# A change to a kernel

A Trainium2 kernel in raw Bass. Each change is traced through the code before it is run; then its result is given, and at the end why.

## The inputs

From the reference program:

~~~python
kernel_name = 'mk_seq_postln_d2_jaxref_r8_5e0c7b'
~~~

The reference program's inputs, by name, type and shape:

~~~text
L0_attn_x: float32 [4, 512, 256]
L0_attn_q_kernel: float32 [256, 256]
L0_attn_k_kernel: float32 [256, 64]
L0_attn_v_kernel: float32 [256, 64]
L0_attn_out_kernel: float32 [256, 256]
L0_ffn_w_gating: float32 [2, 256, 1024]
L0_ffn_w_linear: float32 [1024, 256]
L1_attn_Wq: float32 [256, 1024]
L1_attn_Wk: float32 [256, 1024]
L1_attn_Wv: float32 [256, 2048]
L1_attn_Wg: float32 [256, 2048]
L1_attn_Ws: float32 [256, 1024]
L1_attn_Wo: float32 [2048, 256]
L1_attn_g_norm_weight: float32 [128]
L1_ffn_SU_ug: float32 [256]
L1_ffn_SU_dp: float32 [1024]
L1_ffn_Wscale_ug: float32 [2048]
L1_ffn_Wscale_dp: float32 [256]
L1_ffn_W_up: float32 [1024, 256]
L1_ffn_W_gate: float32 [1024, 256]
L1_ffn_W_down: float32 [256, 1024]
~~~

## The kernel

This version passes the check below. Parts that the changes do not touch are left out, as marked.

~~~python
import numpy as np
import concourse.bass as bass
from concourse import mybir
from contextlib import ExitStack
BATCH, T, C = 4, 512, 256
TOK = 128
NCH = T // TOK
KT = C // 128
HEADS, KV, HD = 16, 4, 16
QK = C + KV * HD
QKV = C + 2 * KV * HD
FF = 1024
FT = FF // 128
H1, DK, DV = 16, 64, 128
PAIRS = H1 // 2
QKS, VG = 3 * 128, 4 * 128
LN_EPS, RMS_EPS, GNORM_EPS = 1e-5, 1e-6, 1e-5
CLAMP = 32.0
def build_program(nc, a, out, stop=4):
    f32, f16, bf16, f8 = mybir.dt.float32, mybir.dt.float16, mybir.dt.bfloat16, mybir.dt.float8e4
    i32, u16 = mybir.dt.int32, mybir.dt.uint16
    MAGIC = 1.5 * 2.0 ** 20
    ALU, ACT, AX = mybir.AluOpType, mybir.ActivationFunctionType, mybir.AxisListType
    ctx = ExitStack()
    with ctx:
        def sb(name, shape, dt=f32):
            return ctx.enter_context(nc.sbuf_tensor(name + "_sb", shape, dt))
        def sem(name):
            return ctx.enter_context(nc.semaphore(name))
        x = sb("x", [128, BATCH, NCH, C])
        ident = sb("ident", [128, 128])
        ident16 = sb("ident16", [128, 128], f16)
        identb = sb("identb", [128, 128], bf16)
        mask = sb("mask", [128, 128])
        half = sb("half", [128, 8])
        had = sb("had", [128, 2, 128])
        w_out1 = sb("w_out1", [128, H1, C])
        gnorm = sb("gnorm", [128, 1])
        xs = sb("xs", [128, NCH, C])
        res = sb("res", [128, NCH, C])
        bn = sb("bn", [128, NCH, 6])
        moments = sb("moments", [128, NCH, 2])
        ln_var = sb("ln_var", [128, NCH])
        ln_rstd = sb("ln_rstd", [128, NCH])
        A_WORDS, B_WORDS = 16384, 25700
        region_a = sb("region_a", [128, A_WORDS])
        region_b = sb("region_b", [128, B_WORDS])
        at = [0]
        def view(words, pattern=None, **kw):
            v = region_b[:, at[0]:at[0] + words]
            at[0] += words
            assert at[0] <= B_WORDS
            return v.rearrange(pattern, **kw) if pattern else v
        q4t = region_a[:, 0:8192].bitcast(f16).rearrange("p (b h t) -> p b h t", b=BATCH, h=8)
        kzt = region_a[:, 8192:16384].bitcast(f16).rearrange("p (b k z t) -> p b k z t", b=BATCH, k=KV, z=2)
        enc_all = view(BATCH * KV * NCH * 64, "p (u c n) -> p u c n", u=BATCH * KV, c=NCH)
# ... lines 57 to 70 left out
        v_now = view(NCH * 32, "p (c d) -> p c d", c=NCH)
# ... lines 72 to 77 left out
        at[0] = prep_at
        probs = view(4 * 2 * T, "p (s z t) -> p s z t", s=4, z=2)
        enc_sb = view(T)
        rden = view(16)
        w_magic = view(2048)
        at[0] = phase2_at
        enc_now = view(NCH * C, "p (c n) -> p c n", c=NCH)
        enc_t = view(KT * T, "p (k t) -> p k t", k=KT)
        x_e4 = view(NCH * C // 4).bitcast(f8)
        x_b16 = view(NCH * C // 2).bitcast(bf16).rearrange("p (c n) -> p c n", c=NCH)
        xt_b16 = view(KT * T // 2).bitcast(bf16).rearrange("p (k t) -> p k t", k=KT)
        gelu_g = view(T).bitcast(bf16).rearrange("p (s t) -> p s t", s=2)
        hid = view(FT * T // 2).bitcast(bf16)
        hid_magic = view(T).bitcast(bf16)
        hid_sum = view(2 * T)
        hid_r = view(FT * T // 2).bitcast(bf16)
        w_all = region_a[:, 0:KT * PAIRS * (QKS + VG)].rearrange("p (k a n) -> p k a n", k=KT, a=PAIRS)
# ... lines 95 to 99 left out
        w_now = view(KT * QKS, "p (k n) -> p k n", k=KT)
# ... lines 101 to 136 left out
        ps = ctx.enter_context(nc.psum_tensor("ps", [128, 8, 512], f32))
        names = """consts_loaded w0_loaded ident_cast
            xt0_loaded qkv_done ssq_done var_done rstd_done v_copied qn_done ropeparts_done rope_done
            hi_done lo_done q4t_placed kz_placed q4t_copied kzt_copied pads_done kz_zeroed
            v_staged scores_done exp_done probs_free enc_copied enc_turned rden_done enc_done
            ff0_loaded w_magic_ready w_sum_ready w_raw_used enc_staged enc0_turned enc0_t_ready out0_done
            res_ready bn_ready moments_ready ln_var_ready ln_rstd_ready ln_ready
            x_e4_ready x_b16_ready xb_turned xt_b16_ready gate0_done up0_done gelu_ready hid_ready
            exp2_ready magic_ready hid_sum_ready hid_r_ready down0_done
            w1_loaded gnorm_folded xs_staged x_turned xt_ready w_staged
            q_done k_done s_done vg_done q_ready k_ready s_clipped e_ready vg_read gate_ready
            a_done a_masked k_turned e_turned ktok_ready etok_ready csum_ready cinv_ready
            dv_done dk_done statek_ready statev_ready ok_done okn_ready ok_turned top_ready shifted_ready
            pv_ready total_ready pv_turned pc_ready b_done b_masked o_done ssq1_ready total2_ready var1_ready
            gain_ready og_ready og_turned ot_ready wo_done
            w2_loaded wu_done wu_scaled wd_done wd_stage x4_staged x4_turned xt4_ready gate1_done up1_done silu_ready
            hid1_ready down1_done out_stored""".split()
        S = {n: sem(n) for n in names}
        (consts_loaded, w0_loaded, ident_cast, xt0_loaded, qkv_done, ssq_done, var_done, rstd_done, v_copied,
         qn_done, ropeparts_done, rope_done, hi_done, lo_done, q4t_placed, kz_placed, q4t_copied, kzt_copied,
         pads_done, kz_zeroed, v_staged, scores_done, exp_done, probs_free, enc_copied, enc_turned, rden_done,
         enc_done, ff0_loaded, w_magic_ready, w_sum_ready, w_raw_used, enc_staged, enc0_turned, enc0_t_ready,
         out0_done, res_ready, bn_ready, moments_ready, ln_var_ready, ln_rstd_ready, ln_ready, x_e4_ready,
         x_b16_ready, xb_turned, xt_b16_ready, gate0_done, up0_done, gelu_ready, hid_ready, exp2_ready,
         magic_ready, hid_sum_ready, hid_r_ready, down0_done, w1_loaded, gnorm_folded, xs_staged, x_turned,
         xt_ready, w_staged, q_done, k_done, s_done, vg_done, q_ready, k_ready, s_clipped, e_ready, vg_read,
         gate_ready, a_done, a_masked, k_turned, e_turned, ktok_ready, etok_ready, csum_ready, cinv_ready,
         dv_done, dk_done, statek_ready, statev_ready, ok_done, okn_ready, ok_turned, top_ready,
         shifted_ready, pv_ready, total_ready, pv_turned, pc_ready, b_done, b_masked, o_done, ssq1_ready,
         total2_ready, var1_ready, gain_ready, og_ready, og_turned, ot_ready, wo_done, w2_loaded, wu_done,
         wu_scaled, wd_done, wd_stage, x4_staged, x4_turned, xt4_ready, gate1_done, up1_done, silu_ready,
         hid1_ready, down1_done, out_stored) = [S[n] for n in names]
        UNITS = BATCH * KV
        PAIRSTEPS = 2 * NCH
        def ln_power(pool, n):
            pool.wait_ge(ln_var_ready, n + 1)
            nc.gpsimd.tensor_tensor(ln_rstd[:, :], ln_var[:, :], half[:, 0:NCH], ALU.pow).then_inc(ln_rstd_ready, 1)
        def layer_norm(dve, n, dst):
            dve.wait_ge(res_ready, n + 1)
            for c in range(NCH):
                last = nc.vector.bn_stats(bn[:, c, :], res[:, c, :])
            last.then_inc(bn_ready, 1)
            dve.wait_ge(bn_ready, n + 1)
            for c in range(NCH):
                last = nc.vector.bn_aggr(moments[:, c, :], bn[:, c, :])
            last.then_inc(moments_ready, 1)
            dve.wait_ge(moments_ready, n + 1)
            nc.vector.tensor_scalar(ln_var[:, :].unsqueeze(2), moments[:, :, 1:2], LN_EPS, None, ALU.add).then_inc(ln_var_ready, 1)
            dve.wait_ge(ln_rstd_ready, n + 1)
            for c in range(NCH):
                last = nc.vector.tensor_scalar(dst[:, c, :], res[:, c, :], moments[:, c, 0:1], ln_rstd[:, c:c + 1],
                                               ALU.subtract, ALU.mult)
            last.then_inc(ln_ready, 1)
        block = ctx.enter_context(nc.Block())
        @block.sync
        def _(sp):
            for dst, src in ((w_qkv, a["w_qkv"]), (ident[:, :], a["ident"]),
                             (cos_t, a["cos"]), (sin_t, a["sin"])):
                sp.dma_start(dst, src).then_inc(w0_loaded, 16)
            with sp.Fori(0, BATCH) as b:
                sp.wait_ge(qkv_done, b * NCH)
                sp.dma_start(xt0, a["x_t"][b]).then_inc(xt0_loaded, 16)
            for dst, src in ((x[:, :, :, :], a["x"]), (mask[:, :], a["mask"]),
                             (w_out0, a["w_out0"]), (had[:, :, :], a["had"])):
                sp.dma_start(dst, src).then_inc(consts_loaded, 16)
            for n in range(3):
                if n:
                    sp.wait_ge(w_raw_used, n)
                sp.dma_start(w_raw, a["w_ff0"][n]).then_inc(ff0_loaded, 16)
            sp.wait_ge(enc_done, UNITS)
            for k in range(KT):
                sp.dma_start(w_all[:, k], a["w_all"][:, k]).then_inc(w1_loaded, 16)
            sp.dma_start(w_out1[:, :, :], a["w_out1"]).then_inc(w1_loaded, 16)
            sp.dma_start(gnorm[:, :], a["gnorm"]).then_inc(w1_loaded, 16)
            if stop == 3:
                sp.wait_ge(ln_ready, 3 * BATCH)
                sp.dma_start(out, x[:, :, :, :]).then_inc(out_stored, 16)
                sp.wait_ge(out_stored, 16)
            sp.wait_ge(wo_done, BATCH)
            for dst, src in ((wu_raw, a["w_ug"]), (wd_raw, a["w_down"]), (su_ug, a["su_ug"]), (su_dp, a["su_dp"]),
                             (ws_ug, a["ws_ug"]), (ws_dp, a["ws_dp"])):
                sp.dma_start(dst, src).then_inc(w2_loaded, 16)
            with sp.Fori(0, BATCH) as b:
                sp.wait_ge(ln_ready, 3 * BATCH + b + 1)
                sp.dma_start(out[:, bass.ds(b, 1)], x[:, bass.ds(b, 1)]).then_inc(out_stored, 16)
            sp.wait_ge(out_stored, 16 * BATCH)
            if stop == 2:
                sp.wait_ge(ln_ready, 2 * BATCH)
                sp.dma_start(out, x[:, :, :, :]).then_inc(out_stored, 16)
                sp.wait_ge(out_stored, 16)
        @block.gpsimd
        def _(pool):
            nc.gpsimd.memset(half[:, :], -0.5)
            nc.gpsimd.memset(v_all[:, :, :, :, 16:17], 1.0)
            nc.gpsimd.memset(v_all[:, :, :, :, 17:32], 0.0)
            nc.gpsimd.memset(kz, 0.0).then_inc(pads_done, 1)
            pool.wait_ge(pads_done, 1)
            nc.gpsimd.memset(v_now, 0.0).then_inc(probs_free, 2)
            pool.wait_ge(probs_free, 2)
            with pool.Fori(0, BATCH) as b:
                pool.wait_ge(var_done, b + 1)
                nc.gpsimd.tensor_tensor(rstd0, var0, half[:, :].rearrange("p (k c) -> p k c", k=2),
                                        ALU.pow).then_inc(rstd_done, 1)
            v_flat = v_all.rearrange("p b k c d -> p (b k) c d")
            with pool.Fori(0, UNITS) as u:
                pool.wait_ge(v_copied, BATCH)
                pool.wait_ge(probs_free, u * NCH + 2)
                nc.gpsimd.tensor_scalar(v_now, v_flat[:, bass.ds(u, 1)].rearrange("p a c d -> p (a c) d"), 1.0, None, ALU.mult).then_inc(v_staged, 1)
            pool.wait_ge(enc_done, UNITS)
            with pool.Fori(0, BATCH) as b:
                pool.wait_ge(enc0_turned, b)
                nc.gpsimd.tensor_scalar(enc_now.rearrange("p c (k n) -> p c k n", k=KV),
                                        enc_all[:, bass.ds(b * KV, KV)].rearrange("p k c n -> p c k n"),
                                        1.0, None, ALU.mult).then_inc(enc_staged, 1)
                for n in range(2):
                    ln_power(pool, b * 2 + n)
            pool.wait_ge(w1_loaded, 4 * 16)
            nc.gpsimd.tensor_scalar(w_out1[:, :, :], w_out1[:, :, :], gnorm[:, :], 0.5, ALU.mult,
                                    ALU.mult).then_inc(gnorm_folded, 1)
            pool.wait_ge(ln_ready, 2 * BATCH)
            nc.gpsimd.memset(qz[0], 0.0)
            nc.gpsimd.memset(qz[1], 0.0)
            nc.gpsimd.memset(pcz, 0.0).then_inc(pads_done, 1)
            with pool.Fori(0, BATCH) as b:
                pool.wait_ge(x_turned, b)
                nc.gpsimd.tensor_scalar(xs[:, :, :], x[:, bass.ds(b, 1)].rearrange("p a c n -> p (a c) n"), 1.0, None,
                                        ALU.mult).then_inc(xs_staged, 1)
                def stage_weights(it, p):
                    pool.wait_ge(s_done, it)
                    nc.gpsimd.tensor_scalar(w_now, w_all[:, :, bass.ds(p, 1), 0:QKS].rearrange("p k a n -> p k (a n)"),
                                            1.0, None, ALU.mult).then_inc(w_staged, 1)
                def gain_power(it):
                    pool.wait_ge(var1_ready, it + 1)
                    nc.gpsimd.tensor_tensor(gain, var1, half[:, :], ALU.pow).then_inc(gain_ready, 1)
                stage_weights(b * PAIRS, 0)
                with pool.Fori(0, PAIRS - 1) as p:
                    stage_weights(b * PAIRS + p + 1, p + 1)
                    gain_power(b * PAIRS + p)
                gain_power(b * PAIRS + (PAIRS - 1))
                ln_power(pool, 2 * BATCH + b)
            with pool.Fori(0, BATCH) as b:
                pool.wait_ge(down1_done, b)
                pool.wait_ge(res_ready, 3 * BATCH + b)
                pool.wait_ge(ln_ready, 3 * BATCH)
                nc.gpsimd.tensor_scalar(xs[:, :, :], x[:, bass.ds(b, 1)].rearrange("p a c n -> p (a c) n"), 1.0, None,
                                        ALU.mult).then_inc(x4_staged, 1)
                ln_power(pool, 3 * BATCH + b)
        @block.scalar
        def _(act):
            act.wait_ge(pads_done, 1)
            with act.Fori(0, BATCH) as b:
                for c in range(NCH):
# ... lines 289 to 316 left out
            with act.Fori(0, BATCH) as b:
                act.wait_ge(enc0_turned, b + 1)
                nc.scalar.copy(enc_t, ps[:, 0:2, :]).then_inc(enc0_t_ready, 1)
                act.wait_ge(xb_turned, b + 1)
                nc.scalar.copy(xt_b16.rearrange("p k t -> p (k t)"), ps[:, 0, :].bitcast(bf16)).then_inc(xt_b16_ready, 1)
                for m in range(FT):
                    act.wait_ge(gate0_done, b * FT + (m + 1))
                    act.wait_ge(hid_ready, b * FT + max(m - 1, 0))
                    nc.scalar.activation(gelu_g[:, m % 2], ps[:, 4 + 2 * (m % 2), :],
                                         ACT.Gelu_apprx_tanh).then_inc(gelu_ready, 1)
            act.wait_ge(pads_done, 2)
            def act_project(it, j):
                for step in act_project_steps(it, j):
                    step()
            def act_project_steps(it, j):
                def queries():
                    act.wait_ge(q_done, it + 1)
                    nc.scalar.activation(qz[j][0:64, 0, :], ps[0:64, 0, :], ACT.Copy, scale=DK ** -0.5)
                    nc.scalar.activation(qz[j][64:128, 1, :], ps[64:128, 0, :], ACT.Copy,
                                         scale=DK ** -0.5).then_inc(q_ready, 1)
                def gates():
                    act.wait_ge(s_clipped, it + 1)
                    nc.scalar.activation(et[j], clipped, ACT.Exp).then_inc(e_ready, 1)
                def values(c):
                    def f():
                        act.wait_ge(vg_done, it * NCH + (c + 1))
                        act.wait_ge(gate_ready, it * NCH + max(c - 1, 0))
                        nc.scalar.copy(v1[j][:, c, :], ps[:, (c + 1) % 2, 0:256])
                        nc.scalar.activation(tanh_g[:, c % 2], ps[:, (c + 1) % 2, 256:512], ACT.Tanh,
                                             scale=0.5).then_inc(vg_read, 1)
                    return f
# ... lines 348 to 387 left out
        def _(dve):
# ... lines 389 to 396 left out
            with dve.Fori(0, BATCH) as b:
# ... lines 398 to 417 left out
                dve.wait_ge(ropeparts_done, b + 1)
                nc.vector.tensor_tensor(rope_a, rope_a, rope_b, ALU.add).then_inc(rope_done, 1)
                dve.wait_ge(hi_done, b + 1)
                qv = rope_a[:, :, 0:C].rearrange("p c (h d) -> p c h d", d=HD)
# ... lines 422 to 431 left out
            for n, dst in enumerate((w_ff0[:, 0, :], w_ff0[:, 1, :], w_lin0.rearrange("p k n -> p (k n)"))):
# ... lines 433 to 435 left out
                nc.vector.tensor_scalar(w_magic.bitcast(i32), w_raw.bitcast(i32), 0x7F800000, None,
                                        ALU.bitwise_and).then_inc(w_magic_ready, 1)
                dve.wait_ge(w_magic_ready, 2 * n + 1)
                nc.vector.tensor_scalar(w_magic, w_magic, 2.0 ** -6, MAGIC, ALU.max, ALU.mult).then_inc(w_magic_ready, 1)
                dve.wait_ge(w_magic_ready, 2 * n + 2)
                nc.vector.tensor_tensor(w_sum, w_raw, w_magic, ALU.add).then_inc(w_sum_ready, 1)
                dve.wait_ge(w_sum_ready, n + 1)
                nc.vector.tensor_tensor(dst, w_sum, w_magic, ALU.subtract).then_inc(w_raw_used, 1)
            with dve.Fori(0, UNITS) as u:
                dve.wait_ge(probs_free, u * NCH + (NCH + 2))
# ... lines 446 to 451 left out
                nc.vector.tensor_tensor(enc_all[:, bass.ds(u, 1)].rearrange("p a c (g d) -> p (a c g) d", g=4),
                                        turned[:, :, :, 0:16].rearrange("p c g d -> p (c g) d"),
                                        rden.unsqueeze(2).to_broadcast([128, 16, 16]), ALU.mult).then_inc(enc_done, 1)
            dve.wait_ge(consts_loaded, 4 * 16)
            with dve.Fori(0, BATCH) as b:
                dve.wait_ge(out0_done, b + 1)
                dve.wait_ge(ln_ready, 2 * b)
                nc.vector.tensor_tensor(res[:, :, :], x[:, bass.ds(b, 1)].rearrange("p a c n -> p (a c) n"),
                                        ps[:, 2:4, :].rearrange("p s (c n) -> p (s c) n", c=2), ALU.add).then_inc(res_ready, 1)
                layer_norm(dve, 2 * b, xs)
                dve.wait_ge(ln_ready, 2 * b + 1)
                xs_flat = xs[:, :, :].rearrange("p c n -> p (c n)")
                nc.vector.tensor_copy(x_e4, xs_flat, saturate=False).then_inc(x_e4_ready, 1)
                dve.wait_ge(x_e4_ready, b + 1)
                nc.vector.tensor_copy(x_b16.rearrange("p c n -> p (c n)"), x_e4).then_inc(x_b16_ready, 1)
                for m in range(FT):
                    dve.wait_ge(gelu_ready, b * FT + (m + 1))
                    dve.wait_ge(up0_done, b * FT + (m + 1))
                    nc.vector.tensor_tensor(hid[:, m * T:(m + 1) * T], gelu_g[:, m % 2], ps[:, 5 + 2 * (m % 2), :],
                                            ALU.mult).then_inc(hid_ready, 1)
                    if m % 2:
                        w, n = slice((m - 1) * T, (m + 1) * T), b * (FT // 2) + m // 2
                        dve.wait_ge(hid_ready, b * FT + (m + 1))
                        nc.vector.tensor_scalar(hid_magic.bitcast(u16), hid[:, w].bitcast(u16), 0x7F80, None,
                                                ALU.bitwise_and).then_inc(exp2_ready, 1)
                        dve.wait_ge(exp2_ready, n + 1)
                        nc.vector.tensor_scalar(hid_magic, hid_magic, 2.0 ** -6, MAGIC, ALU.max,
                                                ALU.mult).then_inc(magic_ready, 1)
                        dve.wait_ge(magic_ready, n + 1)
                        nc.vector.tensor_tensor(hid_sum, hid[:, w], hid_magic, ALU.add).then_inc(hid_sum_ready, 1)
                        dve.wait_ge(hid_sum_ready, n + 1)
                        nc.vector.tensor_tensor(hid_r[:, w], hid_sum, hid_magic, ALU.subtract).then_inc(hid_r_ready, 1)
                dve.wait_ge(down0_done, b + 1)
                dve.wait_ge(ln_ready, 2 * b + 1)
                nc.vector.tensor_tensor(res[:, :, :], xs[:, :, :], ps[:, 2:4, :].rearrange("p s (c n) -> p (s c) n", c=2),
                                        ALU.add).then_inc(res_ready, 1)
                layer_norm(dve, 2 * b + 1, x[:, bass.ds(b, 1)].rearrange("p a c n -> p (a c) n"))
            dve.wait_ge(pads_done, 2)
            def dve_project_steps(it, j):
                def keys():
                    dve.wait_ge(k_done, it + 1)
                    nc.vector.tensor_copy(kt_[j], ps[:, 1, :]).then_inc(k_ready, 1)
                def clip():
                    dve.wait_ge(s_done, it + 1)
                    dve.wait_ge(e_ready, it)
                    nc.vector.tensor_scalar(clipped, ps[:, 0, :], CLAMP, -CLAMP, ALU.min, ALU.max).then_inc(s_clipped, 1)
                def gate(c):
                    def f():
                        dve.wait_ge(vg_read, it * NCH + (c + 1))
                        nc.vector.scalar_tensor_tensor(gs[j][:, c, :], tanh_g[:, c % 2], 1.0, ps[:, (c + 1) % 2, 256:512],
                                                       ALU.add, ALU.mult).then_inc(gate_ready, 1)
                    return f
                return [keys, clip] + [gate(c) for c in range(NCH)]
            mask_all = mask[:, :].unsqueeze(1).to_broadcast([128, 2 * NCH, TOK])
            def dve_pair(it, j, nxt):
                dve.wait_ge(a_done, it + 1)
                nc.vector.tensor_tensor(am.rearrange("p c h t -> p (c h) t"),
                                        ps[:, 2:4, :].rearrange("p s (a t) -> p (s a) t", t=TOK), mask_all,
                                        ALU.mult).then_inc(a_masked, 1)
                dve.wait_ge(e_turned, it + 1)
                nc.vector.tensor_copy(etok.rearrange("p c n -> p (c n)"), ps[:, 5, :]).then_inc(etok_ready, 1)
# ... lines 513 to 617 left out
        def _(pe):
# ... lines 619 to 648 left out
            def scores(u, k):
                sc, j = k // 2, k % 2
                for z in range(2):
                    last = nc.tensor.matmul(ps[:, 2 * (k % 2) + z, :], kzf[:, bass.ds(u * 1024 + (z * T + sc * TOK), TOK)],
                                            q4f[:, bass.ds(u * 1024 + j * T, T)], start=True, stop=True)
                last.then_inc(scores_done, 1)
            def unit(u, last_unit):
                for sc in range(NCH):
# ... lines 657 to 662 left out
                    if sc == 0:
                        pe.wait_ge(v_staged, u + 1)
                        pe.wait_ge(enc_copied, u)
                    for g in range(4):
# ... lines 667 to 670 left out
                pe.wait_ge(enc_copied, u + 1)
                pe.wait_ge(enc_done, u)
                for c in range(NCH):
                    last = nc.tensor.transpose(ps[:, 5, c * TOK:(c + 1) * TOK], enc_sb[:, c * TOK:(c + 1) * TOK], ident[:, :])
# ... lines 675 to 677 left out
            with pe.Fori(0, UNITS - 1) as u:
                unit(u, False)
            unit(UNITS - 1, True)
            pe.wait_ge(consts_loaded, 4 * 16)
            pe.wait_ge(w_raw_used, 3)
            with pe.Fori(0, BATCH) as b:
                pe.wait_ge(enc_staged, b + 1)
                pe.wait_ge(xt_b16_ready, b)
                for k in range(KT):
                    for c in range(NCH):
                        last = nc.tensor.transpose(ps[:, k, c * TOK:(c + 1) * TOK], enc_now[:, c, k * 128:(k + 1) * 128],
                                                   ident[:, :])
                last.then_inc(enc0_turned, 1)
                pe.wait_ge(enc0_t_ready, b + 1)
                pe.wait_ge(res_ready, 2 * b)
                for c in range(NCH):
                    for k in range(KT):
                        last = nc.tensor.matmul(ps[:, 2 + c // 2, (c % 2) * C:(c % 2 + 1) * C],
                                                enc_t[:, k, c * TOK:(c + 1) * TOK], w_out0[:, k, :],
                                                start=(k == 0), stop=(k == KT - 1))
                last.then_inc(out0_done, 1)
                pe.wait_ge(x_b16_ready, b + 1)
                for k in range(KT):
                    for c in range(NCH):
                        last = nc.tensor.transpose(ps[:, 0, :].bitcast(bf16)[:, k * T + c * TOK:k * T + (c + 1) * TOK],
                                                   x_b16[:, c, k * 128:(k + 1) * 128], identb[:, :])
                last.then_inc(xb_turned, 1)
                pe.wait_ge(xt_b16_ready, b + 1)
                for m in range(FT):
                    pe.wait_ge(hid_ready, b * FT + max(m - 1, 0))
                    for g, done in ((0, gate0_done), (1, up0_done)):
                        for k in range(KT):
# ... lines 710 to 712 left out
                        last.then_inc(done, 1)
                pe.wait_ge(hid_r_ready, (b + 1) * (FT // 2))
                for c in range(NCH):
                    for k in range(FT):
                        last = nc.tensor.matmul(ps[:, 2 + c // 2, (c % 2) * C:(c % 2 + 1) * C],
                                                hid_r[:, k * T + c * TOK:k * T + (c + 1) * TOK], w_lin0[:, k, :],
                                                start=(k == 0), stop=(k == FT - 1))
                last.then_inc(down0_done, 1)
            pe.wait_ge(pads_done, 2)
            pe.wait_ge(w1_loaded, 4 * 16)
            def pe_project_steps(it, p, j):
                def project(bank, n, free, done):
                    def f():
                        free()
                        if n == 0:
                            pe.wait_ge(w_staged, it + 1)
                        for k in range(KT):
                            last = nc.tensor.matmul(ps[:, bank, :], w_now[:, k, n * 128:(n + 1) * 128], xt[:, k, :],
                                                    start=(k == 0), stop=(k == KT - 1))
                        last.then_inc(done, 1)
                    return f
                def values(c):
                    def f():
                        if c == 0:
                            pe.wait_ge(k_ready, it + 1)
                        elif c == 1:
                            pe.wait_ge(s_clipped, it + 1)
                        else:
                            pe.wait_ge(gate_ready, it * NCH + (c - 1))
                        for k in range(KT):
                            last = nc.tensor.matmul(ps[:, (c + 1) % 2, :], xt[:, k, c * TOK:(c + 1) * TOK],
                                                    w_all[:, k, bass.ds(p, 1), QKS:].rearrange("p a n -> p (a n)"),
                                                    start=(k == 0), stop=(k == KT - 1))
                        last.then_inc(vg_done, 1)
                    return f
                return [project(0, 0, lambda: pe.wait_ge(gate_ready, it * NCH), q_done),
                        project(1, 1, lambda: None, k_done),
                        project(0, 2, lambda: pe.wait_ge(q_ready, it + 1), s_done)] + [values(c) for c in range(NCH)]
            def pe_pair(it, j, nxt):
                pe.wait_ge(k_ready, it + 1)
                pe.wait_ge(q_ready, it + 1)
                pe.wait_ge(b_masked, it)
                for c in range(NCH):
                    w = slice(c * TOK, (c + 1) * TOK)
                    last = nc.tensor.matmul(ps[:, 2 + c // 2, (c % 2) * 256:(c % 2 + 1) * 256], kt_[j][:, w], qz[j][:, :, w],
                                            start=True, stop=True)
                last.then_inc(a_done, 1)
                pe.wait_ge(ot_ready, it)
                pe.wait_ge(e_ready, it + 1)
                for c in range(3):
                    last = nc.tensor.transpose(ps[:, 4, c * 128:(c + 1) * 128], kt_[j][:, c * TOK:(c + 1) * TOK], ident[:, :])
                last.then_inc(k_turned, 1)
                for c in range(NCH):
                    last = nc.tensor.transpose(ps[:, 5, c * 128:(c + 1) * 128], et[j][:, c * TOK:(c + 1) * TOK], ident[:, :])
                last.then_inc(e_turned, 1)
                if nxt:
                    nxt[0]()
                    nxt[1]()
                pe.wait_ge(etok_ready, it + 1)
                pe.wait_ge(ktok_ready, it + 1)
                pe.wait_ge(vg_read, it * NCH + NCH)
                pe.wait_ge(og_ready, it)
# ... lines 775 to 787 left out
                for c in range(NCH):
                    for h in range(2):
# ... lines 790 to 793 left out
                        last = nc.tensor.matmul(ps[m, 4, w], etok[:, c, m], am[:, c, h, :], start=(c == 0), stop=True)
                last.then_inc(ok_done, 1)
                if nxt:
                    nxt[2]()
                    nxt[3]()
                pe.wait_ge(okn_ready, it + 1)
                for c in range(NCH):
                    w = slice(c * TOK, (c + 1) * TOK)
                    last = nc.tensor.transpose(ps[:, 5, w], okn[:, w], ident[:, :])
                last.then_inc(ok_turned, 1)
                if nxt:
                    nxt[4]()
# ... lines 806 to 815 left out
                last.then_inc(b_done, 1)
                pe.wait_ge(statev_ready, it * 3 + 3)
                pe.wait_ge(b_masked, it + 1)
                for c in range(NCH):
# ... lines 820 to 829 left out
                pe.wait_ge(og_ready, it + 1)
                for h in range(2):
                    for c in range(NCH):
                        last = nc.tensor.transpose(ps[:, 4 + h, c * TOK:(c + 1) * TOK], og[:, c, h, :], ident[:, :])
                last.then_inc(og_turned, 1)
            with pe.Fori(0, BATCH) as b:
                pe.wait_ge(xs_staged, b + 1)
                for k in range(KT):
                    for c in range(NCH):
                        last = nc.tensor.transpose(ps[:, k, c * TOK:(c + 1) * TOK], xs[:, c, k * 128:(k + 1) * 128], ident[:, :])
                last.then_inc(x_turned, 1)
                pe.wait_ge(xt_ready, b + 1)
                for step in pe_project_steps(b * PAIRS, 0, 0):
                    step()
# ... lines 844 to 847 left out
                pe_pair(b * PAIRS + (PAIRS - 1), 1, None)
                pe.wait_ge(ot_ready, (b + 1) * PAIRS)
                pe.wait_ge(gnorm_folded, 1)
                for c in range(NCH):
                    for h in range(H1):
# ... lines 853 to 856 left out
            pe.wait_ge(w2_loaded, 6 * 16)
            pe.wait_ge(ln_ready, 3 * BATCH)
            for j in range(KT):
                for n in range(4):
# ... lines 861 to 865 left out
            for n in range(4):
                last = nc.tensor.matmul(ps[:, n, :], had[:, 0, :], wd_raw[:, 2 * n:2 * n + 2, :], start=True, stop=True)
            last.then_inc(wd_done, 1)
            pe.wait_ge(wu_scaled, 2)
            pe.wait_ge(wd_stage, 1)
            with pe.Fori(0, BATCH) as b:
                pe.wait_ge(x4_staged, b + 1)
                for k in range(KT):
                    for c in range(NCH):
                        last = nc.tensor.transpose(ps[:, k, c * TOK:(c + 1) * TOK], xs[:, c, k * 128:(k + 1) * 128], ident[:, :])
                last.then_inc(x4_turned, 1)
                pe.wait_ge(xt4_ready, b + 1)
                for m in range(FT):
                    pe.wait_ge(hid1_ready, b * FT + max(m - 1, 0))
                    for g, done in ((1, gate1_done), (0, up1_done)):
                        for k in range(KT):
# ... lines 882 to 887 left out
                for c in range(NCH):
                    for k in range(FT):
                        last = nc.tensor.matmul(ps[:, 2 + c // 2, (c % 2) * C:(c % 2 + 1) * C],
                                                hid1[:, k, c * TOK:(c + 1) * TOK], w_dn[:, k, :],
                                                start=(k == 0), stop=(k == FT - 1))
                last.then_inc(down1_done, 1)
def kernel(**inputs):
    import concourse.bacc as bacc
# ... lines 896 to 898 left out
    def rows(m):
        return np.ascontiguousarray(m.reshape(-1, 128, m.shape[-1]).transpose(1, 0, 2))
    def columns(v):
        return np.ascontiguousarray(v.reshape(-1, 128).T)
# ... lines 903 to 934 left out
    for n, v in a.items():
        v = np.ascontiguousarray(v)
        arrays[f"in_{n}"] = v
        views[n] = nc.dram_tensor(f"in_{n}", v.shape, mybir.dt.from_np(v.dtype), kind="ExternalInput").ap()
    out = nc.dram_tensor("out_x", (128, BATCH, NCH, C), mybir.dt.float32, kind="ExternalOutput").ap()
# ... lines 940 to 943 left out
~~~

## The check

Each version is built for the chip and then run in the instruction-level simulator with its race detector on. The run must end, and the outputs must be finite and agree with the reference within bounds. A version can fail by a data race, a semaphore race, a deadlock, NaN or inf, wrong values, a read of memory that it has not written, or a refusal by the build. The simulator fills memory that was never written with NaN and refuses most reads of bytes that still belong to an earlier tile.

## Change 1, to the kernel above

~~~diff
--- before.py
+++ after.py
@@ -16,7 +16,7 @@
 QKS, VG = 3 * 128, 4 * 128
 LN_EPS, RMS_EPS, GNORM_EPS = 1e-5, 1e-6, 1e-5
 CLAMP = 32.0
-def build_program(nc, a, out, stop=4):
+def build_program(nc, a, out):
     f32, f16, bf16, f8 = mybir.dt.float32, mybir.dt.float16, mybir.dt.bfloat16, mybir.dt.float8e4
     i32, u16 = mybir.dt.int32, mybir.dt.uint16
     MAGIC = 1.5 * 2.0 ** 20
@@ -32,6 +32,7 @@
         ident16 = sb("ident16", [128, 128], f16)
         identb = sb("identb", [128, 128], bf16)
         mask = sb("mask", [128, 128])
+        zeros = sb("zeros", [128, NCH * 32])
         half = sb("half", [128, 8])
         had = sb("had", [128, 2, 128])
         w_out1 = sb("w_out1", [128, H1, C])
@@ -42,7 +43,7 @@
         moments = sb("moments", [128, NCH, 2])
         ln_var = sb("ln_var", [128, NCH])
         ln_rstd = sb("ln_rstd", [128, NCH])
-        A_WORDS, B_WORDS = 16384, 25700
+        A_WORDS, B_WORDS = 16384, 25650
         region_a = sb("region_a", [128, A_WORDS])
         region_b = sb("region_b", [128, B_WORDS])
         at = [0]
@@ -81,9 +82,10 @@
         rden = view(16)
         w_magic = view(2048)
         at[0] = phase2_at
-        enc_now = view(NCH * C, "p (c n) -> p c n", c=NCH)
+        enc_now = view(NCH * C, "p (k c n) -> p k c n", k=KV, c=NCH)
         enc_t = view(KT * T, "p (k t) -> p k t", k=KT)
-        x_e4 = view(NCH * C // 4).bitcast(f8)
+        x_magic = view(NCH * C)
+        x_sum = view(NCH * C)
         x_b16 = view(NCH * C // 2).bitcast(bf16).rearrange("p (c n) -> p c n", c=NCH)
         xt_b16 = view(KT * T // 2).bitcast(bf16).rearrange("p (k t) -> p k t", k=KT)
         gelu_g = view(T).bitcast(bf16).rearrange("p (s t) -> p s t", s=2)
@@ -141,7 +143,7 @@
             v_staged scores_done exp_done probs_free enc_copied enc_turned rden_done enc_done
             ff0_loaded w_magic_ready w_sum_ready w_raw_used enc_staged enc0_turned enc0_t_ready out0_done
             res_ready bn_ready moments_ready ln_var_ready ln_rstd_ready ln_ready
-            x_e4_ready x_b16_ready xb_turned xt_b16_ready gate0_done up0_done gelu_ready hid_ready
+            x_magic_ready x_sum_ready x_b16_ready xb_turned xt_b16_ready gate0_done up0_done gelu_ready hid_ready
             exp2_ready magic_ready hid_sum_ready hid_r_ready down0_done
             w1_loaded gnorm_folded xs_staged x_turned xt_ready w_staged
             q_done k_done s_done vg_done q_ready k_ready s_clipped e_ready vg_read gate_ready
@@ -156,12 +158,12 @@
          qn_done, ropeparts_done, rope_done, hi_done, lo_done, q4t_placed, kz_placed, q4t_copied, kzt_copied,
          pads_done, kz_zeroed, v_staged, scores_done, exp_done, probs_free, enc_copied, enc_turned, rden_done,
          enc_done, ff0_loaded, w_magic_ready, w_sum_ready, w_raw_used, enc_staged, enc0_turned, enc0_t_ready,
-         out0_done, res_ready, bn_ready, moments_ready, ln_var_ready, ln_rstd_ready, ln_ready, x_e4_ready,
-         x_b16_ready, xb_turned, xt_b16_ready, gate0_done, up0_done, gelu_ready, hid_ready, exp2_ready,
-         magic_ready, hid_sum_ready, hid_r_ready, down0_done, w1_loaded, gnorm_folded, xs_staged, x_turned,
-         xt_ready, w_staged, q_done, k_done, s_done, vg_done, q_ready, k_ready, s_clipped, e_ready, vg_read,
-         gate_ready, a_done, a_masked, k_turned, e_turned, ktok_ready, etok_ready, csum_ready, cinv_ready,
-         dv_done, dk_done, statek_ready, statev_ready, ok_done, okn_ready, ok_turned, top_ready,
+         out0_done, res_ready, bn_ready, moments_ready, ln_var_ready, ln_rstd_ready, ln_ready, x_magic_ready,
+         x_sum_ready, x_b16_ready, xb_turned, xt_b16_ready, gate0_done, up0_done, gelu_ready, hid_ready,
+         exp2_ready, magic_ready, hid_sum_ready, hid_r_ready, down0_done, w1_loaded, gnorm_folded, xs_staged,
+         x_turned, xt_ready, w_staged, q_done, k_done, s_done, vg_done, q_ready, k_ready, s_clipped, e_ready,
+         vg_read, gate_ready, a_done, a_masked, k_turned, e_turned, ktok_ready, etok_ready, csum_ready,
+         cinv_ready, dv_done, dk_done, statek_ready, statev_ready, ok_done, okn_ready, ok_turned, top_ready,
          shifted_ready, pv_ready, total_ready, pv_turned, pc_ready, b_done, b_masked, o_done, ssq1_ready,
          total2_ready, var1_ready, gain_ready, og_ready, og_turned, ot_ready, wo_done, w2_loaded, wu_done,
          wu_scaled, wd_done, wd_stage, x4_staged, x4_turned, xt4_ready, gate1_done, up1_done, silu_ready,
@@ -177,6 +179,7 @@
                 last = nc.vector.bn_stats(bn[:, c, :], res[:, c, :])
             last.then_inc(bn_ready, 1)
             dve.wait_ge(bn_ready, n + 1)
+            dve.wait_ge(pads_done, 1)
             for c in range(NCH):
                 last = nc.vector.bn_aggr(moments[:, c, :], bn[:, c, :])
             last.then_inc(moments_ready, 1)
@@ -208,25 +211,35 @@
                 sp.dma_start(w_all[:, k], a["w_all"][:, k]).then_inc(w1_loaded, 16)
             sp.dma_start(w_out1[:, :, :], a["w_out1"]).then_inc(w1_loaded, 16)
             sp.dma_start(gnorm[:, :], a["gnorm"]).then_inc(w1_loaded, 16)
-            if stop == 3:
-                sp.wait_ge(ln_ready, 3 * BATCH)
-                sp.dma_start(out, x[:, :, :, :]).then_inc(out_stored, 16)
-                sp.wait_ge(out_stored, 16)
+            with sp.Fori(0, BATCH) as b:
+                sp.wait_ge(enc0_turned, b)
+                sp.dma_start(enc_now.rearrange("p k c n -> p (k c n)"),
+                             enc_all[:, bass.ds(b * KV, KV)].rearrange("p k c n -> p (k c n)")).then_inc(enc_staged, 16)
+            sp.wait_ge(ln_ready, 2 * BATCH)
+            with sp.Fori(0, BATCH) as b:
+                sp.wait_ge(x_turned, b)
+                sp.dma_start(xs[:, :, :].rearrange("p c n -> p (c n)"),
+                             x[:, bass.ds(b, 1)].rearrange("p a c n -> p (a c n)")).then_inc(xs_staged, 16)
+                with sp.Fori(0, PAIRS) as p:
+                    sp.wait_ge(s_done, b * PAIRS + p)
+                    sp.dma_start(w_now, w_all[:, :, bass.ds(p, 1), 0:QKS].rearrange("p k a n -> p k (a n)")
+                                 ).then_inc(w_staged, 16)
             sp.wait_ge(wo_done, BATCH)
             for dst, src in ((wu_raw, a["w_ug"]), (wd_raw, a["w_down"]), (su_ug, a["su_ug"]), (su_dp, a["su_dp"]),
                              (ws_ug, a["ws_ug"]), (ws_dp, a["ws_dp"])):
                 sp.dma_start(dst, src).then_inc(w2_loaded, 16)
+            sp.wait_ge(ln_ready, 3 * BATCH)
             with sp.Fori(0, BATCH) as b:
+                sp.wait_ge(res_ready, 3 * BATCH + b)
+                sp.dma_start(xs[:, :, :].rearrange("p c n -> p (c n)"),
+                             x[:, bass.ds(b, 1)].rearrange("p a c n -> p (a c n)")).then_inc(x4_staged, 16)
                 sp.wait_ge(ln_ready, 3 * BATCH + b + 1)
                 sp.dma_start(out[:, bass.ds(b, 1)], x[:, bass.ds(b, 1)]).then_inc(out_stored, 16)
             sp.wait_ge(out_stored, 16 * BATCH)
-            if stop == 2:
-                sp.wait_ge(ln_ready, 2 * BATCH)
-                sp.dma_start(out, x[:, :, :, :]).then_inc(out_stored, 16)
-                sp.wait_ge(out_stored, 16)
         @block.gpsimd
         def _(pool):
             nc.gpsimd.memset(half[:, :], -0.5)
+            nc.gpsimd.memset(zeros[:, :], 0.0)
             nc.gpsimd.memset(v_all[:, :, :, :, 16:17], 1.0)
             nc.gpsimd.memset(v_all[:, :, :, :, 17:32], 0.0)
             nc.gpsimd.memset(kz, 0.0).then_inc(pads_done, 1)
@@ -241,13 +254,9 @@
             with pool.Fori(0, UNITS) as u:
                 pool.wait_ge(v_copied, BATCH)
                 pool.wait_ge(probs_free, u * NCH + 2)
-                nc.gpsimd.tensor_scalar(v_now, v_flat[:, bass.ds(u, 1)].rearrange("p a c d -> p (a c) d"), 1.0, None, ALU.mult).then_inc(v_staged, 1)
-            pool.wait_ge(enc_done, UNITS)
+                nc.gpsimd.tensor_tensor(v_now, v_flat[:, bass.ds(u, 1)].rearrange("p a c d -> p (a c) d"),
+                                        zeros[:, :].rearrange("p (c d) -> p c d", c=NCH), ALU.add).then_inc(v_staged, 1)
             with pool.Fori(0, BATCH) as b:
-                pool.wait_ge(enc0_turned, b)
-                nc.gpsimd.tensor_scalar(enc_now.rearrange("p c (k n) -> p c k n", k=KV),
-                                        enc_all[:, bass.ds(b * KV, KV)].rearrange("p k c n -> p c k n"),
-                                        1.0, None, ALU.mult).then_inc(enc_staged, 1)
                 for n in range(2):
                     ln_power(pool, b * 2 + n)
             pool.wait_ge(w1_loaded, 4 * 16)
@@ -258,28 +267,13 @@
             nc.gpsimd.memset(qz[1], 0.0)
             nc.gpsimd.memset(pcz, 0.0).then_inc(pads_done, 1)
             with pool.Fori(0, BATCH) as b:
-                pool.wait_ge(x_turned, b)
-                nc.gpsimd.tensor_scalar(xs[:, :, :], x[:, bass.ds(b, 1)].rearrange("p a c n -> p (a c) n"), 1.0, None,
-                                        ALU.mult).then_inc(xs_staged, 1)
-                def stage_weights(it, p):
-                    pool.wait_ge(s_done, it)
-                    nc.gpsimd.tensor_scalar(w_now, w_all[:, :, bass.ds(p, 1), 0:QKS].rearrange("p k a n -> p k (a n)"),
-                                            1.0, None, ALU.mult).then_inc(w_staged, 1)
                 def gain_power(it):
                     pool.wait_ge(var1_ready, it + 1)
                     nc.gpsimd.tensor_tensor(gain, var1, half[:, :], ALU.pow).then_inc(gain_ready, 1)
-                stage_weights(b * PAIRS, 0)
-                with pool.Fori(0, PAIRS - 1) as p:
-                    stage_weights(b * PAIRS + p + 1, p + 1)
+                with pool.Fori(0, PAIRS) as p:
                     gain_power(b * PAIRS + p)
-                gain_power(b * PAIRS + (PAIRS - 1))
                 ln_power(pool, 2 * BATCH + b)
             with pool.Fori(0, BATCH) as b:
-                pool.wait_ge(down1_done, b)
-                pool.wait_ge(res_ready, 3 * BATCH + b)
-                pool.wait_ge(ln_ready, 3 * BATCH)
-                nc.gpsimd.tensor_scalar(xs[:, :, :], x[:, bass.ds(b, 1)].rearrange("p a c n -> p (a c) n"), 1.0, None,
-                                        ALU.mult).then_inc(x4_staged, 1)
                 ln_power(pool, 3 * BATCH + b)
         @block.scalar
         def _(act):
@@ -461,9 +455,15 @@
                 layer_norm(dve, 2 * b, xs)
                 dve.wait_ge(ln_ready, 2 * b + 1)
                 xs_flat = xs[:, :, :].rearrange("p c n -> p (c n)")
-                nc.vector.tensor_copy(x_e4, xs_flat, saturate=False).then_inc(x_e4_ready, 1)
-                dve.wait_ge(x_e4_ready, b + 1)
-                nc.vector.tensor_copy(x_b16.rearrange("p c n -> p (c n)"), x_e4).then_inc(x_b16_ready, 1)
+                nc.vector.tensor_scalar(x_magic.bitcast(i32), xs_flat.bitcast(i32), 0x7F800000, None,
+                                        ALU.bitwise_and).then_inc(x_magic_ready, 1)
+                dve.wait_ge(x_magic_ready, 2 * b + 1)
+                nc.vector.tensor_scalar(x_magic, x_magic, 2.0 ** -6, MAGIC, ALU.max, ALU.mult).then_inc(x_magic_ready, 1)
+                dve.wait_ge(x_magic_ready, 2 * b + 2)
+                nc.vector.tensor_tensor(x_sum, xs_flat, x_magic, ALU.add).then_inc(x_sum_ready, 1)
+                dve.wait_ge(x_sum_ready, b + 1)
+                nc.vector.tensor_tensor(x_b16.rearrange("p c n -> p (c n)"), x_sum, x_magic,
+                                        ALU.subtract).then_inc(x_b16_ready, 1)
                 for m in range(FT):
                     dve.wait_ge(gelu_ready, b * FT + (m + 1))
                     dve.wait_ge(up0_done, b * FT + (m + 1))
@@ -681,11 +681,11 @@
             pe.wait_ge(consts_loaded, 4 * 16)
             pe.wait_ge(w_raw_used, 3)
             with pe.Fori(0, BATCH) as b:
-                pe.wait_ge(enc_staged, b + 1)
+                pe.wait_ge(enc_staged, b * 16 + 16)
                 pe.wait_ge(xt_b16_ready, b)
                 for k in range(KT):
                     for c in range(NCH):
-                        last = nc.tensor.transpose(ps[:, k, c * TOK:(c + 1) * TOK], enc_now[:, c, k * 128:(k + 1) * 128],
+                        last = nc.tensor.transpose(ps[:, k, c * TOK:(c + 1) * TOK], enc_now[:, 2 * k:2 * k + 2, c, :],
                                                    ident[:, :])
                 last.then_inc(enc0_turned, 1)
                 pe.wait_ge(enc0_t_ready, b + 1)
@@ -725,7 +725,7 @@
                     def f():
                         free()
                         if n == 0:
-                            pe.wait_ge(w_staged, it + 1)
+                            pe.wait_ge(w_staged, it * 16 + 16)
                         for k in range(KT):
                             last = nc.tensor.matmul(ps[:, bank, :], w_now[:, k, n * 128:(n + 1) * 128], xt[:, k, :],
                                                     start=(k == 0), stop=(k == KT - 1))
@@ -833,7 +833,7 @@
                         last = nc.tensor.transpose(ps[:, 4 + h, c * TOK:(c + 1) * TOK], og[:, c, h, :], ident[:, :])
                 last.then_inc(og_turned, 1)
             with pe.Fori(0, BATCH) as b:
-                pe.wait_ge(xs_staged, b + 1)
+                pe.wait_ge(xs_staged, b * 16 + 16)
                 for k in range(KT):
                     for c in range(NCH):
                         last = nc.tensor.transpose(ps[:, k, c * TOK:(c + 1) * TOK], xs[:, c, k * 128:(k + 1) * 128], ident[:, :])
@@ -869,7 +869,7 @@
             pe.wait_ge(wu_scaled, 2)
             pe.wait_ge(wd_stage, 1)
             with pe.Fori(0, BATCH) as b:
-                pe.wait_ge(x4_staged, b + 1)
+                pe.wait_ge(x4_staged, b * 16 + 16)
                 for k in range(KT):
                     for c in range(NCH):
                         last = nc.tensor.transpose(ps[:, k, c * TOK:(c + 1) * TOK], xs[:, c, k * 128:(k + 1) * 128], ident[:, :])
~~~

### Trace

1. The hunks, in order.
 - `stop` leaves the signature, along with its two store blocks.
 - `zeros` [128,128] f32 is added, and `B_WORDS` goes from 25700 to 25650.
 - `enc_now` becomes `p k c n`. `x_e4` (256 words) is replaced by `x_magic` and `x_sum` (1024 words each).
 - Semaphore `x_e4_ready` becomes `x_magic_ready` and `x_sum_ready`.
 - `layer_norm` gains a wait on `pads_done`.
 - The sync queue gains DMAs for `enc_staged`, `xs_staged`, `w_staged` and `x4_staged`, and the matching gpsimd copies go.
 - `v_now` is now made by adding `zeros`.
 - Vector rounds `xs` by magic add and subtract.
 - PE waits become multiples of 16, and one transpose slices `enc_now[:, 2 * k:2 * k + 2, c, :]`.

2. Space. Words per partition before: x 4096, ident 128, ident16 64, identb 64, mask 128, half 8, had 256, w_out1 4096, gnorm 1, xs 1024, res 1024, bn 24, moments 8, ln_var 4, ln_rstd 4, region_a 16384, region_b 25700. The total is 53013 words, or 212052 bytes. After: +128 −50 = 53091 words, or 212364 bytes. The Trainium skill's SBUF page gives about 208 KiB usable, so roughly 450 bytes remain before any padding. Inside region_b the views grow by 1792 words; `phase2_at` is in left-out lines, so the assert cannot be evaluated here.

3. `zeros`. Is it written before `v_now` reads it? `memset(zeros[:, :], 0.0)` precedes `memset(kz, 0.0).then_inc(pads_done, 1)` on gpsimd, and `pool.wait_ge(pads_done, 1)` follows before any use. Each core also touches only its own partitions in both. Shapes are [128,4,32] on all three operands, in SBUF. The value x + 0 equals the old x * 1. Closed by that wait.

4. The magic rounding. `0x7F800000` keeps the exponent, giving 2^e; the floor is 2^-6. The product 1.5·2^20·2^e has an fp32 step of 2^(e−3), so three mantissa bits remain, as in e4m3. For b=0, `x_magic_ready` is 1 then 2, and the waits are 1 and 2. For b=3, the waits are 7 and 8, after 7 and 8 increments. `x_sum_ready` is awaited at b+1. Is `x_magic` of b+1 written while the subtract of b still reads it? `dve.wait_ge(down0_done, b + 1)` lies between, and PE reached that point after `x_b16_ready`, which the subtract increments. Closed.

5. `enc_now`. The first DMA follows `sp.wait_ge(enc_done, UNITS)`, kept earlier on sync, so `enc_all` is complete although the gpsimd wait went. For b=0 `enc0_turned` ≥ 0, and PE waits 16. For b=1, `enc0_turned` ≥ 1 means the transposes of b=0 are done; PE waits 32. For b=3 PE waits 64. Only one DMA on that semaphore is in flight at a time, so partial counts cannot mix. Layout: channel 128k..128k+127 is heads 2k and 2k+1 with 64 columns each, and the slice gives 2×64=128 columns in the same order. The partition axis is still dim 0.

6. `xs` in phase 3. Sync waits `ln_ready` ≥ 8, so DVE's phase-2 writes of `x` and uses of `xs` are over. For b=1, `x_turned` ≥ 1 covers PE's reads of batch 0. Other phase-3 readers of `xs`, if any, lie in left-out vector lines, and no guess is made. PE waits 16, 32, 48, 64, with one DMA in flight per value.

7. `w_now`. WAR first: for it=1, `sp.wait_ge(s_done, b * PAIRS + p)` asks `s_done` ≥ 1, after PE finished the three projections of pair 0. For it=31 it asks 31. PE waits `it * 16 + 16`, so 16, 32, …, 512. A DMA is issued only after PE consumed the previous count. No mixing of increments arises.

8. The source of that same DMA. Who orders the loads of `w_all` with the first read of it? The writers are `sp.dma_start(w_all[:, k], a["w_all"][:, k]).then_inc(w1_loaded, 16)` for k=0,1. The removed gpsimd `stage_weights` ran after `pool.wait_ge(w1_loaded, 4 * 16)`. That wait stays on gpsimd; the read is now on sync, whose stream shows no wait on `w1_loaded`.

9. Does another wait carry that order? For b=0, p=0 sync has passed `enc_done` ≥ 16 (before the loads), `enc0_turned` ≥ 0..3, `ln_ready` ≥ 8, `x_turned` ≥ 0 and `s_done` ≥ 0. The last two are met at once. `ln_ready` ≥ 8 comes from phase-2 vector work. Its feeds are PE (`consts_loaded`, `w_raw_used`, `enc_staged`), scalar copies and gelu, and gpsimd `ln_power`, all of which run before `pool.wait_ge(w1_loaded, 4 * 16)`. PE's own `pe.wait_ge(w1_loaded, 4 * 16)` also comes after its phase-2 loop. No printed phase-2 wait on `w1_loaded` itself leads to `ln_ready`.

10. Does the shared sync queue close it? The Trainium skill's DMA page states that a DMA reading what an earlier DMA writes may see stale data even on the same engine and queue, and that the completion semaphore is the ordering. So the shared queue alone does not order the p=0 read of `w_all[:, :, 0, 0:QKS]` after both loads. From p=1 on, `s_done` ≥ 1 implies PE passed `w1_loaded` 64, so only the first staging copy has no wait on `w1_loaded` behind it. In time the loads likely finish during phase 2, so values would probably come out right.

11. Phase 4. Sync waits `ln_ready` ≥ 12, then `res_ready` ≥ 12+b before rewriting `xs`. The vector add for b follows PE's `down1_done`, which covers the removed `down1_done` wait. x4 waits are 16 to 64. The store of `x[b]` waits `ln_ready` 13+b; `out_stored` 64 ends it. No cycle: sync's `w_now` waits need only earlier projections, and gpsimd's `gain_power` loop still covers pairs 0..7.

12. Remainder. The added `pads_done` ≥ 1 wait in `layer_norm` is met long before and cannot block. One more semaphore stays under the 256 on the core, of which some are reserved.

13. Weighing. Counts, values and liveness hold on the printed lines. The likely fault is the first `w_now` DMA, which reads `w_all` with no wait on `w1_loaded` before it. The forecast is a data race on `w_all`; doubt remains over whether the detector treats DMAs of one queue as ordered, which would let the version through.

Verdict before the run: it fails with a data race (chance of passing: 36 in 100).

### Result

The version was refused by the build.

~~~text
AssertionError: matmul: the stationary operand (lhsT) lowers to [[25650, 128], [256, 2], [1, 64]], which must be a [K, M] pattern with exactly one free dimension (got 3 dims including the partition dim); slice or rearrange lhsT so its free dims merge (the compiler back end: "RHS AP can only have one free dimension")
  line 940, in kernel: build_program(nc, views, out)
  line 617, in build_program: @block.tensor
  line 688, in _: last = nc.tensor.transpose(ps[:, k, c * TOK:(c + 1) * TOK], enc_now[:, 2 * k:2 * k + 2, c, :],
~~~

## Trying a fix

The message refuses the transpose's stationary operand. Change 1 laid `enc_now` out as `p k c n`, with 4 heads, 4 chunks and 64 columns, so one head step is 4 * 64 = 256 words and the slice `enc_now[:, 2 * k:2 * k + 2, c, :]` lowers to `[256, 2], [1, 64]`. The two runs of 64 are not adjacent and cannot merge; 25650 is the partition step of `region_b`. One repair is to put the 128 columns of each transpose side by side. Storing `enc_now` as `p c n` and letting four DMAs, one per head, place their 64 columns does this while the staging stays on sync. Each adds 16, so PE must wait for 64 a batch. The other changed copies keep their layouts. The first read of `w_all`, raised in step 8, has no sync wait on `w1_loaded` before it; the patch adds one for all four `w1_loaded` DMAs.

~~~diff
--- before.py
+++ after.py
@@ -83,5 +83,5 @@
         w_magic = view(2048)
         at[0] = phase2_at
-        enc_now = view(NCH * C, "p (k c n) -> p k c n", k=KV, c=NCH)
+        enc_now = view(NCH * C, "p (c n) -> p c n", c=NCH)
         enc_t = view(KT * T, "p (k t) -> p k t", k=KT)
         x_magic = view(NCH * C)
@@ -214,6 +214,8 @@
             with sp.Fori(0, BATCH) as b:
                 sp.wait_ge(enc0_turned, b)
-                sp.dma_start(enc_now.rearrange("p k c n -> p (k c n)"),
-                             enc_all[:, bass.ds(b * KV, KV)].rearrange("p k c n -> p (k c n)")).then_inc(enc_staged, 16)
+                for k in range(KV):
+                    sp.dma_start(enc_now[:, :, k * 64:(k + 1) * 64],
+                                 enc_all[:, bass.ds(b * KV + k, 1)].rearrange("p a c n -> p (a c) n")).then_inc(enc_staged, 16)
+            sp.wait_ge(w1_loaded, 4 * 16)
             sp.wait_ge(ln_ready, 2 * BATCH)
             with sp.Fori(0, BATCH) as b:
@@ -682,9 +684,9 @@
             pe.wait_ge(w_raw_used, 3)
             with pe.Fori(0, BATCH) as b:
-                pe.wait_ge(enc_staged, b * 16 + 16)
+                pe.wait_ge(enc_staged, b * 64 + 64)
                 pe.wait_ge(xt_b16_ready, b)
                 for k in range(KT):
                     for c in range(NCH):
-                        last = nc.tensor.transpose(ps[:, k, c * TOK:(c + 1) * TOK], enc_now[:, 2 * k:2 * k + 2, c, :],
+                        last = nc.tensor.transpose(ps[:, k, c * TOK:(c + 1) * TOK], enc_now[:, c, k * 128:(k + 1) * 128],
                                                    ident[:, :])
                 last.then_inc(enc0_turned, 1)
~~~

The stationary operand becomes one run of 128 columns. PE waits for 64, 128, 192 and 256, each the full count of all DMAs issued so far, and `enc0_turned` holds back the next batch. No space is added. The `w1_loaded` wait follows its own four loads on sync and cannot block. The main doubt is a left-out vector read of `xs` in phase 3: sync no longer follows the residual before restaging `xs`, as gpsimd did through `ln_power`. Chance of passing: 70 in 100.

The patched version passed the check.

The pass confirms that the merged operand builds and that counts of 64 per batch hold in the simulator; the patched version was not run on a chip. The patch cures the fault. It gives up the single copy per batch for four DMAs. The run does not prove a `w_all` race. The doubt over `xs` was a guess at left-out lines.

## Why change 1 failed

The rule comes from the message: a stationary operand is a [K, M] pattern with exactly one free dimension, and the data operand of `nc.tensor.transpose` is one. Before the change, `enc_now[:, c, k * 128:(k + 1) * 128]` was one contiguous run of 128, because the gpsimd copy did the reordering of heads while staging.

The order that step 8 asked for has its own rule, from the Trainium skill's DMA page: a read of what an earlier DMA writes has to wait for that DMA's completion semaphore, and sharing the queue is not a substitute. Before the change, `pool.wait_ge(w1_loaded, 4 * 16)` gave that order.

On a chip. The build refuses this version, so no program exists and nothing reaches a chip.

The trace in hindsight. Step 5 went wrong. It wrote "the slice gives 2×64=128 columns in the same order. The partition axis is still dim 0" and stopped at element count and order. It took a pattern with two free dims for a legal stationary operand; both strides could be read from the `view` line. The old slice beside it, one contiguous run, was the contrast to test.

Steps 8 to 10 and 13 ranked a race on `w_all` first. The build stopped before the simulator could judge it, and the patched version adds the wait, so neither run shows whether the race detector would have reported it.

Step 5's argument on partial counts held for one DMA per batch. With four on one semaphore, PE has to wait for all four, which the count of 64 a batch does.

To carry over. When a change re-lays out a buffer that feeds a TensorE transpose or matmul, write the sliced operand as [step, count] pairs and check that the stationary operand's free dims merge into one, not only that the element count and order are right.
